# A change to a kernel

A Trainium2 kernel in raw Bass. Each change is traced through the code before it is run; then its result is given, and at the end why.

## The inputs

From the reference program:

~~~python
kernel_name = 'mk_cond_resid_d4_seqx_r2_4a7519'
~~~

The reference program's inputs, by name, type and shape:

~~~text
x: float32 [16, 512, 512]
cond_1024: float32 [16, 512]
itok_BxS_2_50255: int32 [16, 512]
L0_cond_conv_b: float32 [512]
L0_cond_Wp: float32 [512, 128]
L0_cond_bp: float32 [128]
L0_cond_Ws: float32 [512, 64]
L0_cond_bs: float32 [64]
L0_cond_A_log: float32 [64]
L0_cond_dt_log: float32 [64]
L0_cond_Wo: float32 [64, 512]
L0_cond_bo: float32 [512]
L1_cond_Wx: float32 [512, 2048]
L1_cond_Wh: float32 [512, 2048]
L1_cond_b: float32 [2048]
L2_cond_time_maa_k: float32 [512]
L2_cond_time_maa_r: float32 [512]
L2_cond_w_recept: float32 [512, 512]
L2_cond_w_key: float32 [16, 512, 1024]
L2_cond_w_value: float32 [16, 1024, 512]
~~~

## The kernel

This version passes the check below. Parts that the changes do not touch are left out, as marked.

~~~python
from contextlib import ExitStack
import concourse.bass as bass
from concourse import mybir
F32 = mybir.dt.float32
I32 = mybir.dt.int32
F32R = mybir.dt.float32r
ALU = mybir.AluOpType
ACT = mybir.ActivationFunctionType
AX = mybir.AxisListType
P = 128
B, T, D = 16, 512, 512
KD = D // P
H = 512
N_STATE = 64
TAPS = 16
# ... lines 16 to 18 left out
LSTEPS = 16
LTILE = LSTEPS * B
NLT = T // LSTEPS
HALO = (TAPS - 1) * B
WIN = HALO + LTILE
# ... lines 24 to 28 left out
HCOLS = 2 * P
NBLK = 4 * H // P
# ... lines 31 to 33 left out
class Carver:
    SLAB = 212800
    def __init__(self, nc, ctx):
        self.nc, self.top, self.last, self.made = nc, 0, 0, 0
        self.base = -(-nc.sbuf_base // 32) * 32
        ctx.enter_context(nc.sbuf_tensor("slab", [P, self.SLAB // 4], F32))
    def __call__(self, *shape, dt=F32, at=None):
# ... lines 41 to 43 left out
        self.last = self.top if at is None else at
        if at is None:
# ... lines 46 to 48 left out
        return self.nc.alloc_sbuf_tensor_at(f"buf{self.made}", [P, *shape], dt, offset=self.base + self.last)[:]
def build(nc, ins, out):
    x2_d = nc.dram_tensor("x2_scratch", (P, KD, B, T), F32, kind="Internal").ap()
    slot_d = nc.dram_tensor("slot_scratch", (NTOK,), I32, kind="Internal").ap()
    rows_d = nc.dram_tensor("expert_in_scratch", (E * CAP, D), F32, kind="Internal").ap()
    y_d = nc.dram_tensor("expert_out_scratch", (E * CAP + 1, D), F32, kind="Internal").ap()
    with ExitStack() as ctx:
        carve = Carver(nc, ctx)
        banks = [ctx.enter_context(nc.psum_tensor(f"bank{i}", [P, 512], F32)) for i in range(8)]
        ident = carve(P)
        cond = carve(KD, B)
        slot, place = carve(NTILE).bitcast(I32), carve(NTILE).bitcast(I32)
        keep = dict(ident=ident, cond=cond, slot=slot, place=place)
        base = carve.top
        recur_phase(nc, ctx, ins, carve, banks, keep, x2_d, slot_d, rows_d, y_d)
        carve.top = base
        expert_phase(nc, ctx, ins, carve, banks, keep, rows_d, y_d)
        carve.top = base
        finish_phase(nc, ctx, ins, carve, banks, keep, x2_d, y_d, out)
def recur_phase(nc, ctx, ins, carve, banks, keep, x2_d, slot_d, rows_d, y_d):
    ident, cond, slot, place = keep["ident"], keep["cond"], keep["slot"], keep["place"]
# ... lines 70 to 75 stand in the diff
    xw = [carve(LSTEPS, NBLK, B) for _ in range(2)]
    xw_at = carve.last - 4 * LSTEPS * NBLK * B
    window = carve(KD, WIN)
    center = carve(KD, LTILE)
    conv = carve(KD, LTILE)
    x1_hi, x1_lo = ([carve(KD, LTILE, dt=F32R) for _ in range(2)] for _ in range(2))
    stream = [carve(KD, B, 1 + LSTEPS) for _ in range(4)]
    zeros = carve(ZROWS * D, at=carve.last - 4 * KD * (B + LTILE))
    hist = carve(KD, LSTEPS * B)
    mix, rows = carve(KD, P), carve(D)
    wp, ws = carve(KD, 2 * N_STATE), carve(KD, N_STATE)
    wo_pair, wo_rest = carve(D, dt=F32R), carve(D, dt=F32R)
    bias, conv_b, maa_k, maa_last, maa_now = carve(NBLK), carve(KD), carve(KD), carve(KD), carve(KD)
    bp_b, bp_c, bs, a_log, dt_log = [carve(1)[0:N_STATE] for _ in range(5)]
    delta, decay = carve(1)[0:N_STATE], carve(1)[0:N_STATE]
    scratch = carve(8)[0:N_STATE]
    index = carve(1).bitcast(I32)
    decays = carve(B, LSTEPS)[0:N_STATE]
    c_gate, z_relu, z_abs = [carve(LTILE)[0:N_STATE] for _ in range(3)]
    drive, state = carve(B, LSTEPS)[0:N_STATE], carve(B, LSTEPS)[0:N_STATE]
    y = carve(LTILE)[0:N_STATE]
    y_pair, y_high = carve(LTILE, dt=F32R), carve(LTILE, dt=F32R)
    turned_g = [carve(8, 32) for _ in range(2)]
    wo = carve(D, at=carve.last - 4 * 8 * 32)
    pre = [carve(8, B) for _ in range(2)]
    gate = [carve(6, B) for _ in range(2)]
    gcand, cell, term_f, term_i, tanh_c = ([carve(2, B) for _ in range(2)] for _ in range(5))
    slot_i = carve(SEG).bitcast(I32)
    bo_rows, ones = mix.rearrange("p k n -> p (k n)"), rows[:, 0:LTILE]
    BO_HIGH, BO_LOW, OUT_ROWS = 64, 96, 97
    at = xw_at
    ids, hashed = carve(SEG, at=at).bitcast(I32), carve(SEG, at=at + 256).bitcast(I32)
# ... lines 108 to 114 stand in the diff
        (conv_b, ins["conv_b"]), (wp, ins["Wp"]), (ws, ins["Ws"]), (wo[0:N_STATE], ins["Wo"]),
        (wo[N_STATE:], ins["Wo"]), (bo_rows[BO_HIGH:BO_HIGH + 1], ins["bo"]), (bo_rows[BO_LOW:BO_LOW + 1], ins["bo"]), (bp_b, ins["bp"][0]), (bp_c, ins["bp"][1]), (bs, ins["bs"]),
        (a_log, ins["A_log"]), (dt_log, ins["dt_log"]), (maa_k, ins["maa_k"]), (bias, ins["b"])]
    small_loads = 16 * len(small)
    names = ["ids_landed", "cond_landed", "consts", "steps", "offsets_made", "slots_stored", "slots_landed",
             "small_landed", "wx_landed", "wh_landed", "zeros_made", "zero_stored", "wx_hi_ready", "wx_ready",
             "window_zeroed", "bufs_zeroed", "gate_zeroed", "rest_zeroed", "wo_high", "wo_ready", "y_ones", "y_made", "y_high_ready", "small_ready", "conv_done", "proj_part",
# ... lines 122 to 130 stand in the diff
    x_dram = ins["xT"]
    LOT, ENDS = 8, 4
    CONVS = KD * TAPS
    CONV_AT = [[0, 5, 10, 15, 18, 21, 24, 28, 32], [0, 5, 10, 13, 17, 20, 23, 27, 32]]
    PROJECT_AT, INPUTS_AT, PROJECT_NEXT_AT, OUTPUTS_AT = 1, (7, 14), 9, (10, 11)
    SOFT_AT, SCAN_AT, BLOCK_AT, SPLIT_AT, KEEP_X2_AT = 2, 4, (11, 12), (12, 13), (7, 15)
    SCALE_AT, MIX_AT, TURN_AT, ROWS_AT = (4, 9), (5, 10), (6, 13), (7, 14)
    LOW_AT = (13, 14)
    def tiles(eng, body):
        for n in range(ENDS):
            body(n, n // 2, n % 4, 4)
        with eng.Fori(1, (NLT - 2 * ENDS) // LOT + 1) as lot:
            for i in range(LOT):
                body(LOT * lot - (LOT - ENDS) + i, LOT // 2 * lot - (LOT - ENDS) // 2 + i // 2, i % 4, 4)
        for n in range(NLT - ENDS, NLT):
# ... lines 146 to 151 stand in the diff
        return slice(st * B, (st + 1) * B)
    with nc.Block() as block:
        @block.sync
        def _(sp):
            def load_center(m):
                if later(m, 1):
                    sp.wait_ge(s["x1_ready"], 2 * m)
# ... lines 159 to 179 stand in the diff
            src = slot_d.rearrange("(b c t) -> b t c", b=B, t=STEPS)
            for b in range(B):
                sp.dma_start(slot[b * STEPS:(b + 1) * STEPS, :], src[b], allow_slow_non_contiguous=True)\
                    .then_inc(s["slots_landed"], 16)
            sp.dma_start(place, slot_d.rearrange("(c p) -> p c", p=P), allow_slow_non_contiguous=True)\
                .then_inc(s["slots_landed"], 16)
            def tile(n, pair, four, ahead):
                if later(n, 1):
                    sp.wait_ge(s["x2_done"], 2 * n)
                    sp.sem_inc(s["sp_passed"], 1)
                    sp.dma_start(x2_d.rearrange("p c b t -> p (c b) t")[:, :, bass.ds((n - 1) * LSTEPS, LSTEPS)],
                                 stream[four - 1].rearrange("p c b t -> p (c b) t")[:, :, 1:])\
                        .then_inc(s["x2_stored"][(four + 1) % 2], 16)
                if ahead >= 4:
                    load_window(n + 4, 0)
                if ahead >= 3:
                    load_center(n + 3)
                if ahead >= 4:
                    load_window(n + 4, 1)
            tiles(sp, tile)
            sp.wait_ge(s["x2_done"], 2 * NLT)
            sp.dma_start(x2_d.rearrange("p c b t -> p (c b) t")[:, :, (NLT - 1) * LSTEPS:],
                         stream[3].rearrange("p c b t -> p (c b) t")[:, :, 1:])\
                .then_inc(s["x2_stored"][1], 16)
            for par in range(2):
                sp.wait_ge(s["x2_stored"][par], 16 * NLT // 2)
        @block.gpsimd
        def _(pool):
            g = nc.gpsimd
            g.memset(window[:, :, 0:HALO], 0.0).then_inc(s["window_zeroed"], 1)
            g.memset(ident, 0.0).then_inc(s["consts"], 1)
            g.memset(before, 0.0).then_inc(s["consts"], 1)
            g.memset(segment, 1.0).then_inc(s["consts"], 1)
            g.iota(expert_no, pattern=[[1, E], [0, SEG]], base=0, channel_multiplier=0,
                   allow_small_or_imprecise_dtypes=True).then_inc(s["consts"], 1)
            g.iota(slot_base, pattern=[[CAP, E], [0, SEG]], base=-1 - E * CAP, channel_multiplier=0,
                   allow_small_or_imprecise_dtypes=True).then_inc(s["consts"], 1)
            pool.wait_ge(s["consts"], 5)
            g.affine_select(out=ident, in_=ident, compare_op=ALU.not_equal, fill=1.0, base=0,
                            pattern=[[-1, P]], channel_multiplier=1).then_inc(s["consts"], 1)
            g.affine_select(out=before, in_=before, compare_op=ALU.is_ge, fill=1.0, base=0,
                            pattern=[[-1, P]], channel_multiplier=1).then_inc(s["consts"], 1)
            g.memset(segment[:, :, 0:1], 0.0).then_inc(s["consts"], 1)
# ... lines 223 to 228 left out
            pool.wait_ge(s["cond_landed"], 16)
            for hf in range(2):
                g.tensor_scalar(hist[:, two(hf), at_step(LSTEPS - 1)], cond[:, two(hf), :], 2.0, None, ALU.mult)\
                    .then_inc(s["h_ready"][hf], 1)
            g.memset(zeros, 0.0).then_inc(s["zeros_made"], 1)
            def scatter(m, u):
                r = 2 * m + u
                if later(m, 1) or u:
                    pool.wait_ge(s["scattered"], 16 * r)
                    pool.sem_inc(s["pool_passed"], 1)
                g.tensor_copy(index, slot[:, r:r + 1] if isinstance(r, int) else slot[:, bass.ds(r, 1)])\
                    .then_inc(s["index_ready"], 1)
                pool.wait_ge(s["index_ready"], r + 1)
                pool.wait_ge(s["rows_ready"], r + 1)
                pool.sem_inc(s["pool_passed"], 1)
                g.indirect_dma_start(out=rows_d, out_offset=bass.IndirectOffsetOnAxis(ap=index, axis=0),
                                     in_=rows, in_offset=None, bounds_check=E * CAP - 1,
                                     oob_is_err=False).then_inc(s["scattered"], 16)
            pool.wait_ge(s["zeros_made"], 1)
            pool.wait_ge(s["wh_landed"], 16)
# ... lines 249 to 252 left out
            g.tensor_scalar(stream[0][:, :, :, 0], cond, 2.0, None, ALU.mult).then_inc(s["halo_ready"], 1)
            def tile(n, pair, four, ahead):
                if later(n, 1):
                    pool.wait_ge(s["x2_done"], 2 * n)
                    pool.sem_inc(s["pool_passed"], 1)
                    g.tensor_copy(stream[four][:, :, :, 0], stream[four - 1][:, :, :, LSTEPS])\
                        .then_inc(s["halo_ready"], 1)
                    if isinstance(n, int) and n == 1:
                        pool.wait_ge(s["zero_stored"], 16 * (E * CAP // (ZROWS * P) + 1))
                        pool.wait_ge(s["slots_landed"], 16 * (B + 1))
                    for u in range(2):
                        scatter(n - 1, u)
            tiles(pool, tile)
            for u in range(2):
                scatter(NLT - 1, u)
            pool.wait_ge(s["scattered"], 16 * 2 * NLT)
        @block.tensor
# ... lines 270 to 288 stand in the diff
                if later(m, 1):
                    pe.wait_ge(s["x1_ready"], 2 * m - 1 + q)
                if q == 1 and later(m, 3):
                    pe.wait_ge(s["rows_ready"], 2 * (m - 3) + 1)
                for k in (2 * q, 2 * q + 1):
                    part = out_ps[q][:, (k - 2 * q) * LTILE:(k - 2 * q + 1) * LTILE]
                    mm(part, wo_pair[:, k * P:(k + 1) * P], y_pair, start=True, stop=False)
                    last = mm(part, wo_rest[0:OUT_ROWS, k * P:(k + 1) * P], y_high[0:OUT_ROWS], start=False, stop=True)
                last.then_inc(s["out_done"], 1)
            def turn_rows(m, u):
                r = 2 * m + u
                if later(m, 1) or u:
                    pe.wait_ge(s["rows_ready"], r)
                pe.wait_ge(s["mixed"], KD * (r + 1))
                for k in range(KD):
                    last = nc.tensor.transpose(rows_ps[:, k * P:(k + 1) * P], mix[:, k, :], ident)
                last.then_inc(s["rows_turned"], 1)
            def input_products(m, par, q):
                if q == 0:
                    pe.wait_ge(s["x1_split"], 2 * (m + 1))
                if later(m, 1) or q >= 2:
                    pe.wait_ge(s["xw_ready"], NBLK * m + q - 1)
                cols = slice(q * P, (q + 1) * P)
                for k in range(KD):
                    last = split_products(nc, xw_ps[q % 2][:, 0:LTILE], (wx_hi[:, k, cols], wx_lo[:, k, cols]),
                                          (x1_hi[par][:, k, :], x1_lo[par][:, k, :]), k == 0, k == KD - 1)
                last.then_inc(s["xw_summed"], 1)
            def recur(hf, ks, slot_at):
                for k in ks:
                    for j in range(KD):
                        last = mm(gate_ps[hf][32 * j:32 * j + B, 0:HCOLS], hist[:, k, at_step(slot_at)],
                                  wh[:, k, j * GCOLS + hf * HCOLS:j * GCOLS + (hf + 1) * HCOLS], start=k == 0,
                                  stop=k == KD - 1, skip_group_check=True)
                return last
            pe.wait_ge(s["consts"], 8)
            pe.wait_ge(s["steps"], 6)
            nc.tensor.matmul(psum_off[:, 0:E], before, count[:, :, SEG - 1], start=True,
                             stop=True).then_inc(s["offsets_made"], 1)
# ... lines 327 to 347 stand in the diff
            pe.wait_ge(s["wh_landed"], 16)
            pe.wait_ge(s["gate_zeroed"], 2)
            pe.wait_ge(s["h_ready"][0], 1)
            for hf in range(2):
                recur(hf, (0, 1), LSTEPS - 1)
            def tile(n, pair, four, ahead):
                for st in range(LSTEPS):
                    t = LSTEPS * n + st
                    pe.wait_ge(s["h_ready"][1], t + 1)
                    for hf in range(2):
                        recur(hf, (2, 3), (st - 1) % LSTEPS).then_inc(s["g_done"][hf], 1)
                    if ahead >= 1:
                        input_products(n + 1, (four + 1) % 2, st)
                    if ahead >= 2 and st == PROJECT_AT:
                        project(n + 2, 1)
                    if later(n, 1) and st in TURN_AT:
# ... lines 364 to 367 left out
                    if ahead >= 3 and st in INPUTS_AT:
                        inputs(n + 3, INPUTS_AT.index(st))
                    if ahead >= 2 and st in OUTPUTS_AT:
                        outputs(n + 2, OUTPUTS_AT.index(st))
                    if ahead >= 3 and st == PROJECT_NEXT_AT:
                        project(n + 3, 0)
                    if not (ahead == 0 and st == LSTEPS - 1):
                        pe.wait_ge(s["h_ready"][0], t + 2)
                        pe.wait_ge(s["turned"][1], t + 1)
# ... lines 377 to 382 left out
        def _(act):
            a = nc.scalar.activation
            def soft_first(m):
                act.wait_ge(s["proj_part"], 2 * m + 2)
                if later(m, 1):
                    act.wait_ge(s["y_made"], m)
                a(c_gate, proj_ps[N_STATE:2 * N_STATE, :], ACT.Tanh, bias=bp_c).then_inc(s["gate_c_ready"], 1)
                a(z_relu, proj_ps[0:N_STATE, :], ACT.Relu, bias=bp_b)
                a(z_abs, proj_ps[0:N_STATE, :], ACT.Abs, bias=bp_b).then_inc(s["soft_abs"], 1)
                act.wait_ge(s["soft_abs"], m + 1)
                a(z_abs, z_abs, ACT.Exp, scale=-1.0).then_inc(s["soft_exp"], 1)
            def soft_last(m):
                act.wait_ge(s["soft_exp"], m + 3)
                a(z_abs, z_abs, ACT.Ln, bias=1.0).then_inc(s["soft_ready"], 1)
            def state_high(m):
# ... lines 398 to 400 left out
                a(y_pair[0:N_STATE], y, ACT.Copy).then_inc(s["y_high_ready"], 1)
                a(y_high[0:N_STATE], y, ACT.Copy).then_inc(s["y_high_ready"], 1)
            def split_high(m, four, q):
                act.wait_ge(s["x1_ready"], 2 * m + q + 1)
                if later(m, 2):
                    act.wait_ge(s["xw_summed"], NBLK * (m - 1))
                a(x1_hi[four % 2][:, two(q), :].rearrange("p k (b t) -> p (k b) t", b=B),
                  stream[four][:, two(q), :, 1:].rearrange("p k b t -> p (k b) t"), ACT.Copy)\
                    .then_inc(s["x1_hi_ready"], 1)
            def keep_inputs(m, par, q):
                act.wait_ge(s["xw_summed"], NBLK * m + q + 1)
                a(xw[par][:, :, q, :], xw_ps[q % 2][:, 0:LTILE].rearrange("p (b t) -> p t b", b=B), ACT.Identity,
                  bias=bias[:, q:q + 1], scale=0.5).then_inc(s["xw_ready"], 1)
            def weigh_last(m, four, u):
                r = 2 * m + u
                if later(m, 1) or u:
                    act.wait_ge(s["rows_turned"], r)
                if not later(m, 1):
                    act.wait_ge(s["share_ready"], 2)
                act.wait_ge(s["halo_ready"], m + 1)
                act.wait_ge(s["x2_done"], r + 1)
                for k in range(KD):
                    a(mix[:, k, :].rearrange("p (b t) -> p b t", b=B), stream[four][:, k, :, 8 * u:8 * u + 8],
                      ACT.Copy, scale=maa_last[:, k:k + 1])\
                        .then_inc(s["weighed"], 1)
            def keep_rows(m, u):
                r = 2 * m + u
                act.wait_ge(s["rows_turned"], r + 1)
                if later(m, 1) or u:
                    act.wait_ge(s["scattered"], 16 * r)
                a(rows, rows_ps[:, :], ACT.Copy).then_inc(s["rows_ready"], 1)
            act.dma_start(ids, ins["ids"]).then_inc(s["ids_landed"], 16)
            act.wait_ge(s["rest_zeroed"], 1)
# ... lines 434 to 440 stand in the diff
            a(wo_pair, wo, ACT.Copy, scale=2.0).then_inc(s["wo_high"], 1)
            a(wo_rest[N_STATE:], bo_rows[N_STATE:], ACT.Copy, scale=2.0).then_inc(s["wo_high"], 1)
            for i, src in enumerate((dt_log, a_log)):
                a(scratch[:, i:i + 1], src, ACT.Abs).then_inc(s["small_ready"], 1)
            act.wait_ge(s["small_ready"], 2)
            for i in range(2):
                a(scratch[:, i:i + 1], scratch[:, i:i + 1], ACT.Exp, scale=-1.0).then_inc(s["soft_exp"], 1)
# ... lines 448 to 466 stand in the diff
                for st in range(LSTEPS):
                    t1 = LSTEPS * n + st + 1
                    for hf in range(2):
                        act.wait_ge(s["pre_ready"][hf], t1)
                        a(gate[hf], pre[hf][:, 0:6, :], ACT.Tanh, scale=0.5).then_inc(s["ifo_ready"][hf], 1)
                        a(gcand[hf], pre[hf][:, 6:8, :], ACT.Tanh).then_inc(s["g_ready"][hf], 1)
                        act.wait_ge(s["c_ready"][hf], t1)
                        a(tanh_c[hf], cell[hf], ACT.Tanh, scale=0.5).then_inc(s["tc_ready"][hf], 1)
                    if ahead >= 1:
                        keep_inputs(n + 1, (four + 1) % 2, st)
                    if ahead >= 2 and st == SOFT_AT:
                        soft_first(n + 2)
                    if ahead >= 2 and st == SOFT_AT + 1:
                        soft_last(n + 2)
                    if ahead >= 2 and st == SCAN_AT + 4:
                        state_high(n + 2)
                    if ahead >= 2 and st in SPLIT_AT:
                        split_high(n + 2, (four + 2) % 4, SPLIT_AT.index(st))
                    if later(n, 1) and st in SCALE_AT:
                        weigh_last(n - 1, (four - 1) % 4, SCALE_AT.index(st))
                    if later(n, 1) and st in ROWS_AT:
                        keep_rows(n - 1, ROWS_AT.index(st))
            tiles(act, tile)
            for u in range(2):
                weigh_last(NLT - 1, 3, u)
                keep_rows(NLT - 1, u)
        @block.vector
        def _(dve):
# ... lines 495 to 502 stand in the diff
                    i, k = o // 2, 2 * q + o % 2
                    src = window[:, k, i * B:i * B + LTILE]
                    if i == 0:
# ... lines 506 to 512 stand in the diff
            def add_soft(m):
                dve.wait_ge(s["soft_ready"], m + 1)
                v.tensor_tensor(z_relu, z_relu, z_abs, ALU.add).then_inc(s["bt_ready"], 1)
            def drive_of(m):
                dve.wait_ge(s["bt_ready"], m + 1)
                dve.wait_ge(s["u_part"], 2 * m + 2)
                v.scalar_tensor_tensor(out=drive.rearrange("p b t -> p t b"),
                                       in0=u_ps.rearrange("p (t b) -> p t b", b=B),
                                       scalar=bs, in1=z_relu.rearrange("p (t b) -> p t b", b=B), op0=ALU.add,
                                       op1=ALU.mult).then_inc(s["drive_ready"], 1)
            def scan(m):
                dve.wait_ge(s["drive_ready"], m + 1)
                v.scalar_tensor_tensor(out=drive[:, :, 0], in0=state[:, :, LSTEPS - 1], scalar=decay,
                                       in1=drive[:, :, 0], op0=ALU.mult, op1=ALU.add).then_inc(s["carry_added"], 1)
                dve.wait_ge(s["carry_added"], m + 1)
                v.tensor_tensor_scan(state.rearrange("p b t -> p (b t)"), decays.rearrange("p b t -> p (b t)"),
# ... lines 529 to 544 left out
            def add_block(m, pair, four, q):
                dve.wait_ge(s["center_landed"], 16 * (m + 1))
                dve.wait_ge(s["out_done"], 2 * m + q + 1)
                if q == 0 and isinstance(m, int) and m == 2:
                    dve.wait_ge(s["zero_stored"], 16 * (E * CAP // (ZROWS * P) + 1))
                if q == 0 and later(m, 4):
                    dve.wait_ge(s["x2_stored"][four % 2], 16 * (pair - 1))
                    dve.wait_ge(s["mixed"], 2 * KD * (m - 3))
                    dve.wait_ge(s["halo_ready"], m - 2)
                v.scalar_tensor_tensor(out=stream[four][:, two(q), :, 1:].rearrange("p k b t -> p (k b) t"),
                                       in0=center[:, two(q), :].rearrange("p k (b t) -> p (k b) t", b=B), scalar=2.0,
# ... lines 556 to 562 left out
            def split_low(m, four, q):
                dve.wait_ge(s["x1_hi_ready"], 2 * m + q + 1)
                v.tensor_tensor(x1_lo[four % 2][:, two(q), :].rearrange("p k (b t) -> p (k b) t", b=B),
                                stream[four][:, two(q), :, 1:].rearrange("p k b t -> p (k b) t"),
                                x1_hi[four % 2][:, two(q), :].bitcast(F32).rearrange("p k (b t) -> p (k b) t", b=B),
# ... lines 568 to 577 left out
            def turn(t1, hf):
                dve.wait_ge(s["g_done"][hf], t1)
                v.transpose(turned_g[hf].rearrange("p g b -> p (g b)"), gate_ps[hf][:, 0:HCOLS])\
                    .then_inc(s["turned"][hf], 1)
            def add_inputs(t1, hf, par, st):
                dve.wait_ge(s["turned"][hf], t1)
                v.scalar_tensor_tensor(out=pre[hf], in0=turned_g[hf][:, :, 0:B], scalar=0.5,
                                       in1=xw[par][:, st, 8 * hf:8 * hf + 8, :], op0=ALU.mult,
                                       op1=ALU.add).then_inc(s["pre_ready"][hf], 1)
            def new_cell(t1, hf):
                dve.wait_ge(s["ifo_ready"][hf], t1)
                v.scalar_tensor_tensor(out=term_f[hf], in0=gate[hf][:, 2:4, :], scalar=1.0, in1=cell[hf], op0=ALU.add,
                                       op1=ALU.mult).then_inc(s["terms_ready"][hf], 1)
                dve.wait_ge(s["g_ready"][hf], t1)
                v.scalar_tensor_tensor(out=term_i[hf], in0=gate[hf][:, 0:2, :], scalar=1.0, in1=gcand[hf], op0=ALU.add,
                                       op1=ALU.mult).then_inc(s["terms_ready"][hf], 1)
                dve.wait_ge(s["terms_ready"][hf], 2 * t1)
                v.scalar_tensor_tensor(out=cell[hf], in0=term_f[hf], scalar=0.5, in1=term_i[hf], op0=ALU.mult,
                                       op1=ALU.add).then_inc(s["c_ready"][hf], 1)
            def new_hidden(t1, hf, st):
                dve.wait_ge(s["tc_ready"][hf], t1)
                v.scalar_tensor_tensor(out=hist[:, two(hf), at_step(st)], in0=gate[hf][:, 4:6, :], scalar=1.0,
# ... lines 600 to 613 left out
            dve.wait_ge(consts, 8)
# ... lines 615 to 642 left out
            dve.wait_ge(s["cond_landed"], 16)
            dve.wait_ge(s["window_zeroed"], 1)
            for q in range(2):
                convolve(0, q, 0, CONVS // 2)
# ... lines 647 to 656 left out
            v.tensor_scalar(decay, scratch[:, 3:4], -1.0, 1.0, ALU.mult, ALU.add).then_inc(s["small_ready"], 1)
            dve.wait_ge(s["small_ready"], 8)
            dve.wait_ge(s["bufs_zeroed"], 5)
            flat = decays.rearrange("p b t -> p (b t)")
            v.tensor_scalar(flat, flat, decay, None, ALU.mult).then_inc(s["small_ready"], 1)
            dve.wait_ge(s["small_ready"], 9)
            def split_wx(k):
                dve.wait_ge(s["wx_hi_ready"], k + 1)
                v.tensor_tensor(wx_lo[:, k, :], wx_raw[:, k, :], wx_hi[:, k, :].bitcast(F32),
                                ALU.subtract).then_inc(s["wx_ready"], 1)
            for k in range(2):
                split_wx(k)
            for i in range(5):
                state_part(0, i)
            for k in range(2, KD):
                split_wx(k)
            for q in range(2):
# ... lines 674 to 681 stand in the diff
            for q in range(2):
                add_block(1, 0, 1, q)
            for q in range(2):
                split_low(1, 1, q)
            convolve(2, 1, 0, CONVS // 2)
            def tile(n, pair, four, ahead):
                for st in range(LSTEPS):
                    t1 = LSTEPS * n + st + 1
                    q = st // 8
                    first, last = CONV_AT[q][st % 8:st % 8 + 2] if ahead >= 3 else (0, 0)
                    turn(t1, 0)
                    if st == 0:
                        dve.wait_ge(s["xw_ready"], NBLK * (n + 1))
                    add_inputs(t1, 0, four % 2, st)
                    turn(t1, 1)
                    new_cell(t1, 0)
                    add_inputs(t1, 1, four % 2, st)
                    new_hidden(t1, 0, st)
                    if last > first:
                        convolve(n + 3, q, first, first + 1)
                    new_cell(t1, 1)
                    if last > first:
                        convolve(n + 3, q, first + 1, first + 2)
                    new_hidden(t1, 1, st)
                    if last > first:
                        convolve(n + 3, q, first + 2, last)
# ... lines 708 to 720 left out
def split_products(nc, out, left, right, first, last):
    nc.tensor.matmul(out, left[0], right[0], start=first, stop=False)
    nc.tensor.matmul(out, left[0], right[1], start=False, stop=False)
    return nc.tensor.matmul(out, left[1], right[0], start=False, stop=last)
def expert_phase(nc, ctx, ins, carve, banks, keep, rows_d, y_d):
    ident = keep["ident"]
# ... lines 727 to 737 left out
    t_ps, h_ps, y_ps = banks[0:2], banks[2:6], banks[6:8]
    names = ["turned", "xT_hi_ready", "xT_ready", "h_summed", "relu_ready", "square_ready", "hid_hi_ready",
# ... lines 740 to 752 left out
    def later(e, n):
        return not (isinstance(e, int) and e < n)
    def is_last(e):
        return isinstance(e, int) and e == E - 1
    with nc.Block() as block:
        @block.sync
        def _(sp):
            def load_rows(e, par):
                if later(e, 2):
                    sp.wait_ge(s["turned"], KD * (e - 1))
                src = rows_d[bass.ds(e * CAP, CAP), :].rearrange("(a p) d -> p a d", p=P)
                sp.dma_start(rows[par], src).then_inc(landed[par], 16)
            load_rows(0, 0)
            def one(e, par):
                if later(e, 1):
                    sp.wait_ge(s["wk_ready"], KD * e)
                sp.dma_start(wk_raw, ins["wk"][:, bass.ds(e * KD, KD), :]).then_inc(s["wk_landed"], 16)
                if not is_last(e):
                    load_rows(e + 1, 1 - par)
                if later(e, 1):
                    sp.wait_ge(s["wv_ready"], KF * e)
                sp.dma_start(wv_raw, ins["wv"][:, bass.ds(e * KF, KF), :]).then_inc(s["wv_landed"], 16)
            experts(sp, one)
# ... lines 776 to 785 left out
        def _(pe):
            def turn(e, par, k):
                pe.wait_ge(landed[par], 16 * (e // 2 + 1) if isinstance(e, int) else 8 * (e - par) + 16)
                if later(e, 1) or k >= 2:
                    pe.wait_ge(s["xT_ready"], KD * e + k - 1)
                for a in range(NS):
                    last = nc.tensor.transpose(t_ps[k % 2][:, a * P:(a + 1) * P],
                                               rows[par][:, a, k * P:(k + 1) * P], ident)
                last.then_inc(s["turned"], 1)
            for k in range(KD):
                turn(0, 0, k)
            def one(e, par):
                pe.wait_ge(s["xT_ready"], KD * (e + 1))
                for f in range(KF):
# ... lines 800 to 802 left out
                    for k in range(KD):
                        if f == 0:
                            pe.wait_ge(s["wk_ready"], KD * e + k + 1)
                        last = split_products(nc, h_ps[f % 4][:, :], (wk_hi[:, k, cols], wk_lo[:, k, cols]),
                                              (xT_hi[par][:, k, :], xT_lo[par][:, k, :]), k == 0, k == KD - 1)
                    last.then_inc(s["h_summed"], 1)
                    if f >= TURN_FROM and f < TURN_FROM + KD and not is_last(e):
                        turn(e + 1, 1 - par, f - TURN_FROM)
                for a in range(NS):
# ... lines 812 to 814 left out
                    for f in range(KF):
# ... lines 816 to 818 left out
                        last = split_products(nc, y_ps[a % 2][:, :], (hid_hi[:, f, cols], hid_lo[:, f, cols]),
                                              (wv_hi[:, f, :], wv_lo[:, f, :]), f == 0, f == KF - 1)
                    last.then_inc(s["y_summed"], 1)
            experts(pe, one)
        @block.scalar
        def _(act):
            def split_wk(e):
# ... lines 826 to 828 left out
                for k in range(KD):
                    nc.scalar.activation(wk_hi[:, k, :], wk_raw[:, k, :], ACT.Copy).then_inc(s["wk_hi_ready"], 1)
            split_wk(0)
            def one(e, par):
# ... lines 833 to 835 left out
                for f in range(KF):
# ... lines 837 to 844 left out
                    nc.scalar.activation(wv_hi[:, f, :], wv_raw[:, f, :], ACT.Copy).then_inc(s["wv_hi_ready"], 1)
                if not is_last(e):
                    split_wk(e + 1)
                for a in range(NS):
# ... lines 849 to 853 left out
                    nc.scalar.activation(y[a % 2], y_ps[a % 2][:, :], ACT.Copy).then_inc(s["y_ready"], 1)
            experts(act, one)
        @block.vector
        def _(dve):
            v = nc.vector
            def split_x(e, par, k):
                dve.wait_ge(s["turned"], KD * e + k + 1)
# ... lines 861 to 889 left out
def finish_phase(nc, ctx, ins, carve, banks, keep, x2_d, y_d, out):
    ident, cond, place = keep["ident"], keep["cond"], keep["place"]
    RING, NC = 6, T // P
# ... lines 893 to 908 left out
    r_ps, t_ps, pi = banks[0:2], banks[2:6], banks[6:8]
    names = ["maa_landed", "weights_landed", "halo_ready", "share_ready", "weighed", "xr_ready",
             "r_summed", "gate_ready", "turned",
# ... lines 912 to 921 left out
    with nc.Block() as block:
        @block.sync
        def _(sp):
            def load(i):
                if i >= RING:
                    sp.wait_ge(s["final_ready"], i - RING + 1)
                sp.dma_start(stream[i % RING][:, :, 1:], x2_d[:, :, i, :]).then_inc(landed[i % RING], 16)
            sp.dma_start(maa_r, ins["maa_r"]).then_inc(s["maa_landed"], 16)
            load(0)
            sp.dma_start(wr, ins["wr"]).then_inc(s["weights_landed"], 16)
            for i in range(1, RING):
                if i >= 3:
                    sp.wait_ge(s["weighed"], KD * (i - 2))
                load(i)
            for i in range(B):
                sp.wait_ge(s["final_ready"], i + 1)
                sp.dma_start(out.rearrange("p (k b t) -> p k b t", k=KD, b=B)[:, :, i, :], final).then_inc(stored, 16)
                if i + RING < B:
                    load(i + RING)
            sp.wait_ge(stored, 16 * B)
        @block.gpsimd
        def _(pool):
            g = nc.gpsimd
            def gather(i):
                for c in range(NC):
                    if i >= 2:
                        pool.wait_ge(s["turned"], KD * (i - 1))
                        pool.sem_inc(s["halo_passed"], 1)
                    at = NC * i + c
                    g.indirect_dma_start(out=rows[i % 2][c], out_offset=None, in_=y_d,
                                         in_offset=bass.IndirectOffsetOnAxis(ap=place[:, at:at + 1], axis=0)
# ... lines 953 to 960 left out
            g.iota(places, pattern=[[1, T + 1]], base=0, channel_multiplier=0,
# ... lines 962 to 978 left out
        def _(pe):
            def receptance(i):
                pe.wait_ge(s["xr_ready"], KD * (i + 1))
                for m in range(KD):
                    if i >= 1 or m >= 2:
                        pe.wait_ge(s["gate_ready"], KD * i + m - 1)
                    for k in range(KD):
                        last = nc.tensor.matmul(r_ps[m % 2][:, 0:T], wr[:, k, m * P:(m + 1) * P], xr[i % 2][:, k, :],
                                                start=k == 0, stop=k == KD - 1)
                    last.then_inc(s["r_summed"], 1)
            def turn(i):
                for c in range(NC):
                    pe.wait_ge(gathered[NC * (i % 2) + c], 16 * (i // 2 + 1))
                for k in range(KD):
                    if i >= 1:
                        pe.wait_ge(s["gated_ready"], KD * (i - 1) + k + 1)
                    for c in range(NC):
                        last = nc.tensor.transpose(t_ps[k][:, c * P:(c + 1) * P],
                                                   rows[i % 2][c][:, k * P:(k + 1) * P], ident)
                    last.then_inc(s["turned"], 1)
# ... lines 999 to 1010 left out
        def _(act):
            a = nc.scalar.activation
            def weigh_last(i):
                act.wait_ge(landed[i % RING], 16 * (i // RING + 1))
                act.wait_ge(s["halo_ready"], i + 1)
                for k in range(KD):
                    if i >= 1:
                        act.wait_ge(s["xr_ready"], KD * (i - 1) + k + 1)
                    a(weighed[:, k, :], stream[i % RING][:, k, 0:T], ACT.Copy, scale=maa_last[:, k:k + 1])\
                        .then_inc(s["weighed"], 1)
            def open_gate(i, first, last):
                for m in range(first, last):
# ... lines 1023 to 1025 left out
                    a(gate[i % 2][:, m, :], r_ps[m % 2][:, 0:T], ACT.Tanh, scale=0.5).then_inc(s["gate_ready"], 1)
# ... lines 1027 to 1033 left out
            def exponent(i):
                act.wait_ge(s["inv_ready"], i + 1)
                for k in range(KD):
                    if i >= 1 or k >= 2:
                        act.wait_ge(s["cum_ready"], KD * i + k - 1)
                    a(pi[k % 2][:, 0:T], ax[i % 2][:, k, 0:T], ACT.Exp, scale=column(inv, i, k),
                      accum_out=column(pi_sum, i, k)).then_inc(s["pi_ready"], 1)
            def take_sides(i):
# ... lines 1042 to 1044 left out
                for k in range(KD):
                    a(side[:, k, :], cum[i % 2][:, k, :], ACT.Sign, scale=-BELOW_ONE, bias=column(limit, i, k),
# ... lines 1047 to 1069 left out
        def _(dve):
# ... lines 1071 to 1078 left out
            def combine(i):
                for k in range(KD):
                    u = KD * i + k
                    dve.wait_ge(s["gate_ready"], u + 1)
                    dve.wait_ge(s["turned"], u + 1)
# ... lines 1084 to 1147 left out
def kernel(**inputs):
# ... lines 1149 to 1151 left out
    a = {k: _np.asarray(v) for k, v in inputs.items()}
# ... lines 1153 to 1162 left out
    arrays = {
# ... lines 1164 to 1167 left out
        "Wh": spread(row_gates(a["L1_cond_Wh"])), "Wx": spread(column_gates(a["L1_cond_Wx"])),
        "b": column_gates(a["L1_cond_b"]).reshape(NBLK, P).T,
        "Wp": spread(a["L0_cond_Wp"]), "Ws": spread(a["L0_cond_Ws"]), "Wo": spread(a["L0_cond_Wo"], 1),
        "conv_b": spread(a["L0_cond_conv_b"]), "bo": spread(a["L0_cond_bo"]), "bp": a["L0_cond_bp"],
# ... lines 1172 to 1179 left out
    ins = {k: nc.dram_tensor("in_" + k, v.shape, mybir.dt.from_np(v.dtype), kind="ExternalInput").ap()
           for k, v in arrays.items()}
    for k in ("xT", "xB"):
        ins[k] = ins[k].rearrange("c p n -> p c n")
    for k in ("condT", "Wh", "Wx", "Wp", "Ws", "wr", "wk", "wv"):
        ins[k] = ins[k].rearrange("(k p) n -> p k n", p=P)
    ins["bo"] = ins["bo"].rearrange("(o n) -> o n", o=1)
    for k in ("conv_b", "maa_k", "maa_r"):
        ins[k] = ins[k].rearrange("(k p) -> p k", p=P)
    for k in ("bs", "A_log", "dt_log"):
        ins[k] = ins[k].rearrange("(p o) -> p o", o=1)
    ins["bp"] = ins["bp"].rearrange("(h p o) -> h p o", h=2, o=1)
    out = nc.dram_tensor("out_0", (P, KD * B * T), F32, kind="ExternalOutput").ap()
    with nc.allow_non_contiguous_dma(reason="a few per-feature parameter columns"):
        build(nc, ins, out)
# ... lines 1195 to 1197 left out
~~~

## The check

Each version is built for the chip and then run in the instruction-level simulator with its race detector on. The run must end, and the outputs must be finite and agree with the reference within bounds. A version can fail by a data race, a semaphore race, a deadlock, NaN or inf, wrong values, a read of memory that it has not written, or a refusal by the build. The simulator fills memory that was never written with NaN and refuses most reads of bytes that still belong to an earlier tile.

## Change 1, to the kernel above

~~~diff
--- before.py
+++ after.py
@@ -70,6 +70,7 @@
     taps = cond
     SEG = NTOK // P
     wh = carve(KD, 4 * H)
+    diag = carve(TAPS * KD, P, at=carve.last)
     wx_lo = carve(KD, 4 * H, dt=F32R)
     wx_raw = carve(KD, 4 * H, at=carve.last)
     wx_hi = carve(KD, 4 * H, dt=F32R)
@@ -108,7 +109,9 @@
     expert, slot_f = carve(SEG, at=at + 512), carve(SEG, at=at + 768)
     before, offset = carve(P, at=at + 1024), carve(E, at=at + 1536)
     expert_no, slot_base, onehot, segment, count = (carve(E, SEG, at=at + 2048 + 4096 * i) for i in range(5))
+    window1 = carve(KD, WIN, at=at + 2048 + 4096 * 5)
     gate_ps, xw_ps = banks[0:2], banks[2:4]
+    conv_ps = [banks[2 + k // 2][:, k % 2 * LTILE:(k % 2 + 1) * LTILE] for k in range(KD)]
     proj_ps, u_ps = banks[4][:, 0:LTILE], banks[5][0:N_STATE, 0:LTILE]
     out_ps, rows_ps, psum_off = banks[6:8], banks[7], banks[7]
     small = [
@@ -122,9 +125,9 @@
              "u_part", "gate_c_ready", "soft_abs", "soft_exp", "soft_ready", "bt_ready", "drive_ready",
              "carry_added", "state_ready", "y_ready", "out_done", "x1_ready", "x1_hi_ready", "x1_split",
              "xw_summed", "xw_ready", "x2_done", "halo_ready", "share_ready", "weighed", "mixed",
-             "rows_turned", "rows_ready", "index_ready", "scattered", "pool_passed", "sp_passed", "center_landed"]
+             "rows_turned", "rows_ready", "index_ready", "diag_ready", "conv1_summed", "conv1_ready", "scattered", "pool_passed", "sp_passed", "center_landed"]
     s = {n: ctx.enter_context(nc.semaphore("rc_" + n)) for n in names}
-    halves = ["window_landed", "x2_stored", "g_done", "turned", "pre_ready", "ifo_ready", "g_ready", "terms_ready",
+    halves = ["window_landed", "window1_landed", "x2_stored", "g_done", "turned", "pre_ready", "ifo_ready", "g_ready", "terms_ready",
               "c_ready", "tc_ready", "h_ready"]
     for n in halves:
         s[n] = [ctx.enter_context(nc.semaphore(f"rc_{n}{i}")) for i in range(2)]
@@ -146,6 +149,8 @@
             body(n, n // 2, n % 4, min(4, NLT - 1 - n))
     def later(n, first):
         return not (isinstance(n, int) and n < first)
+    def by_vector(m):
+        return m if isinstance(m, int) and m == 0 else m - 1
     def two(q):
         return slice(2 * q, 2 * q + 2)
     def at_step(st):
@@ -159,21 +164,25 @@
                     sp.sem_inc(s["sp_passed"], 1)
                 sp.dma_start(center, ins["xB"][:, :, bass.ds(m * LTILE, LTILE)]).then_inc(s["center_landed"], 16)
             def load_window(m, q):
-                sp.wait_ge(s["conv_done"], CONVS * (m - 1) + CONVS // 2 * (q + 1))
+                sp.wait_ge(s["conv_done"], CONVS * (m - 2) + CONVS // 2 * (q + 1))
                 sp.sem_inc(s["sp_passed"], 1)
-                sp.wait_ge(s["u_part"], 2 * (m - 1) + q + 1)
+                sp.wait_ge(s["u_part"], q + 1 if isinstance(m, int) and m == 2 else 2 * (m - 1) + q + 1)
                 sp.sem_inc(s["sp_passed"], 1)
                 sp.dma_start(window[:, two(q), :], x_dram[:, two(q), bass.ds(m * LTILE - HALO, WIN)])\
                     .then_inc(s["window_landed"][q], 16)
             sp.dma_start(cond, ins["condT"]).then_inc(s["cond_landed"], 16)
             for q in range(2):
                 sp.dma_start(window[:, two(q), HALO:], x_dram[:, two(q), 0:LTILE]).then_inc(s["window_landed"][q], 16)
+            for q in range(2):
+                sp.dma_start(window1[:, two(q), :], x_dram[:, two(q), LTILE - HALO:2 * LTILE])\
+                    .then_inc(s["window1_landed"][q], 16)
             load_center(0)
-            for m in range(1, 4):
-                for q in range(2):
-                    load_window(m, q)
-                if m < 3:
-                    load_center(m)
+            for q in range(2):
+                load_window(2, q)
+            for m in range(1, 3):
+                load_center(m)
+            for q in range(2):
+                load_window(3, q)
             sp.wait_ge(s["steps"], 13)
             sp.dma_start(slot_d.rearrange("(p i) -> p i", p=P), slot_i).then_inc(s["slots_stored"], 16)
             sp.wait_ge(s["slots_stored"], 16)
@@ -270,19 +279,34 @@
         def _(pe):
             mm = nc.tensor.matmul
             def project(m, q):
-                pe.wait_ge(s["conv_done"], CONVS * m + CONVS // 2 * (q + 1))
+                if isinstance(m, int) and m == 1:
+                    pe.wait_ge(s["conv1_ready"], 2 * (q + 1))
+                else:
+                    pe.wait_ge(s["conv_done"], CONVS * by_vector(m) + CONVS // 2 * (q + 1))
                 if q == 0 and later(m, 1):
                     pe.wait_ge(s["soft_abs"], m)
                 for k in (2 * q, 2 * q + 1):
                     last = mm(proj_ps, wp[:, k, :], conv[:, k, :], start=k == 0, stop=k == KD - 1)
                 last.then_inc(s["proj_part"], 1)
             def inputs(m, q):
-                pe.wait_ge(s["window_landed"][q], 16 * (m + 1))
+                second = isinstance(m, int) and m == 1
+                if second:
+                    pe.wait_ge(s["window1_landed"][q], 16)
+                else:
+                    pe.wait_ge(s["window_landed"][q], 16 * (by_vector(m) + 1))
                 if q == 0 and later(m, 1):
                     pe.wait_ge(s["drive_ready"], m)
                 for k in (2 * q, 2 * q + 1):
-                    last = mm(u_ps, ws[:, k, :], window[:, k, HALO:], start=k == 0, stop=k == KD - 1)
+                    last = mm(u_ps, ws[:, k, :], (window1 if second else window)[:, k, HALO:], start=k == 0,
+                              stop=k == KD - 1)
                 last.then_inc(s["u_part"], 1)
+            def convolve1(k):
+                pe.wait_ge(s["window1_landed"][k // 2], 16)
+                for i in range(TAPS):
+                    pe.wait_ge(s["diag_ready"], TAPS * k + i + 1)
+                    last = mm(conv_ps[k], diag[:, TAPS * k + i, :], window1[:, k, i * B:i * B + LTILE],
+                              start=i == 0, stop=i == TAPS - 1)
+                last.then_inc(s["conv1_summed"], 1)
             def outputs(m, q):
                 pe.wait_ge(s["y_high_ready"], 2 * m + 2)
                 pe.wait_ge(s["y_ready"], m + 1)
@@ -327,21 +351,29 @@
             pe.wait_ge(s["small_landed"], small_loads)
             pe.wait_ge(s["y_ones"], 1)
             pe.wait_ge(s["wo_ready"], 2)
-            for q in range(2):
-                project(0, q)
-                inputs(0, q)
+            convolve1(0)
+            project(0, 0)
+            inputs(0, 0)
+            convolve1(1)
+            convolve1(2)
+            project(0, 1)
+            inputs(0, 1)
+            convolve1(3)
             pe.wait_ge(s["steps"], 7)
             for q in range(2):
                 outputs(0, q)
             for q in range(2):
                 inputs(1, q)
+            for q in range(2):
+                project(1, q)
             pe.wait_ge(s["wx_ready"], KD)
-            for q in range(NBLK):
+            pe.wait_ge(s["conv1_ready"], KD)
+            for q in range(NBLK // 2):
                 input_products(0, 0, q)
             for q in range(2):
-                project(1, q)
-            for q in range(2):
                 outputs(1, q)
+            for q in range(NBLK // 2, NBLK):
+                input_products(0, 0, q)
             for q in range(2):
                 inputs(2, q)
             project(2, 0)
@@ -434,7 +466,6 @@
             for dst, src in small:
                 act.dma_start(dst, src).then_inc(s["small_landed"], 16)
             act.dma_start(wx_raw, ins["Wx"]).then_inc(s["wx_landed"], 16)
-            act.dma_start(wh, ins["Wh"]).then_inc(s["wh_landed"], 16)
             act.wait_ge(s["small_landed"], small_loads)
             act.wait_ge(s["rest_zeroed"], 2)
             a(y_high[N_STATE:], ones[N_STATE:], ACT.Copy).then_inc(s["y_ones"], 1)
@@ -448,19 +479,31 @@
             act.wait_ge(s["soft_exp"], 2)
             for i in range(2):
                 a(scratch[:, i:i + 1], scratch[:, i:i + 1], ACT.Ln, bias=1.0).then_inc(s["small_ready"], 1)
+            act.wait_ge(s["consts"], 8)
+            act.wait_ge(s["cond_landed"], 16)
+            for k in range(KD):
+                for i in range(TAPS):
+                    a(diag[:, TAPS * k + i, :], ident, ACT.Copy, scale=taps[:, k, i:i + 1]).then_inc(s["diag_ready"], 1)
             act.wait_ge(s["wx_landed"], 16)
             for k in range(KD):
                 a(wx_hi[:, k, :], wx_raw[:, k, :], ACT.Copy).then_inc(s["wx_hi_ready"], 1)
             soft_first(0)
             soft_last(0)
             state_high(0)
+            act.wait_ge(s["proj_part"], 2)
+            for k in range(KD):
+                act.wait_ge(s["conv1_summed"], k + 1)
+                a(conv[:, k, :], conv_ps[k], ACT.Identity, bias=conv_b[:, k:k + 1]).then_inc(s["conv1_ready"], 1)
+            act.dma_start(wh, ins["Wh"]).then_inc(s["wh_landed"], 16)
             for q in range(2):
                 split_high(0, 0, q)
-            for q in range(NBLK):
-                keep_inputs(0, 0, q)
             soft_first(1)
             soft_last(1)
+            for q in range(NBLK // 2 - 2):
+                keep_inputs(0, 0, q)
             state_high(1)
+            for q in range(NBLK // 2 - 2, NBLK):
+                keep_inputs(0, 0, q)
             for q in range(2):
                 split_high(1, 1, q)
             def tile(n, pair, four, ahead):
@@ -495,8 +538,9 @@
             v = nc.vector
             steps, consts = s["steps"], s["consts"]
             def convolve(m, q, first, last):
+                base = CONVS * by_vector(m) + CONVS // 2 * q
                 if first == 0:
-                    dve.wait_ge(s["window_landed"][q], 16 * (m + 1))
+                    dve.wait_ge(s["window_landed"][q], 16 * (by_vector(m) + 1))
                     if later(m, 1):
                         dve.wait_ge(s["proj_part"], 2 * (m - 1) + q + 1)
                 for o in range(first, last):
@@ -506,7 +550,7 @@
                         v.tensor_scalar(conv[:, k, :], src, taps[:, k, 0:1], conv_b[:, k:k + 1], ALU.mult,
                                         ALU.add).then_inc(s["conv_done"], 1)
                     else:
-                        dve.wait_ge(s["conv_done"], CONVS * m + CONVS // 2 * q + o - 1)
+                        dve.wait_ge(s["conv_done"], base + o - 1)
                         v.scalar_tensor_tensor(out=conv[:, k, :], in0=src, scalar=taps[:, k, i:i + 1],
                                                in1=conv[:, k, :], op0=ALU.mult,
                                                op1=ALU.add).then_inc(s["conv_done"], 1)
@@ -674,8 +718,6 @@
                 add_block(0, 0, 0, q)
             for q in range(2):
                 split_low(0, 0, q)
-            for q in range(2):
-                convolve(1, q, 0, CONVS // 2)
             convolve(2, 0, 0, CONVS // 2)
             for i in range(5):
                 state_part(1, i)
~~~

### Trace

1. Hunks in diff order.
   - `diag` is carved over `wh`.
   - `window1` is carved at `xw_at` + 22528. `conv_ps` gives four 256-column halves of banks 2 and 3.
   - New semaphores are `diag_ready`, `conv1_summed`, `conv1_ready` and the pair `window1_landed`.
   - `by_vector(m)` maps 0 to 0 and every other m to m - 1.
   - SP: `load_window` thresholds change, `window1` loads are added, and the prologue order becomes windows 2, centers 1 and 2, window 3.
   - PE: `project` and `inputs` branch on m == 1, `convolve1` is added, and the prologue is reordered.
   - ACT: the `wh` DMA moves later, 64 diagonal copies and 4 evacuations into `conv` are added, and `keep_inputs(0, ...)` is split around `state_high(1)`.
   - DVE: `convolve` counts by `by_vector`, and `convolve(1, ...)` is removed.

2. Space of `diag`. `wh` holds 4·2048·4 = 32768 bytes per partition and `diag` 64·128·4 = 32768, an exact fit. `carve(..., at=carve.last)` leaves `last` equal to the start of `wh`, and `wx_lo` is then taken from the top. Does the later `wh` DMA overwrite a diagonal still being read? It is issued after the ACT loop waits `conv1_summed` up to 4. `convolve1(3)` is the last reader, and its increment sits on its last matmul, so the bytes are free.

3. Space of `window1`. Each `xw` is 16·16·16·4 = 16384 bytes, so the pair covers offsets 0 to 32768. The five routing buffers end at 2048 + 5·4096 = 22528. `window1` takes 4·496·4 = 7936 bytes and ends at 30464, inside `xw[1]`. The first printed writer of `xw[1]` is `keep_inputs(1, 1, 0)` in tile 0, behind `xw_summed` 17. PE sums that after `convolve1` and `inputs(1, q)` in its own order, and matmuls complete in that order. The DMA reads columns 16 to 511 of `xT`, which is in bounds.

4. Window 2 loads early. For m = 2 the waits are `conv_done` 32(q+1) and `u_part` q+1. Those counts come from `convolve(0, q)` and `inputs(0, q)`, the only readers of window 0. The Pool memset of the halo precedes them through `window_zeroed`. For m = 3: `conv_done` 64 + 32(q+1) and `u_part` 5 or 6, which means `inputs(2, q)`. A middle m = 10 waits `conv_done` 512 + 32(q+1), where vector tiles 0, 2, ..., 9 give 9·64 = 576 in all. `window_landed` at m is 16·m, since window 1 no longer counts there. The counts agree.

5. `conv` buffer. ACT overwrites it after `proj_part` 2, so `project(0, 1)` has read it. `project(1, q)` waits `conv1_ready` 2(q+1). `convolve(2, q)` waits `proj_part` 3 + q, so it follows `project(1, q)` and the ACT writes. `conv_b` is covered by the earlier `small_landed` wait on ACT, `taps` by `cond_landed` and `ident` by `consts` 8.

6. Could the prologue deadlock?
   - PE runs `convolve1(0)` as `diag_ready` rises, and ACT makes all 64 diagonals before `soft_first(0)`, needing nothing from PE.
   - `outputs(0)` needs `state_high(0)`, which is before the evacuations. `project(1)` needs the evacuations, which follow `conv1_summed` 4, already issued.
   - `input_products(0, 0, 7)` needs `xw_ready` 6. ACT issues exactly q = 0..5 before `state_high(1)`.
   - `outputs(1)` needs `y_high_ready` 4 from `state_high(1)`, and DVE reaches state part 1 after `convolve(2, 0)`, which needs `proj_part` 3.
   - `input_products` q = 8 needs `xw_ready` 7, given after `state_high(1)` by q = 6, whose sum is already made.
   - SP's center 2 needs `x1_ready` 4 from `add_block(1)`, which needs center 1 and `out_done`. Window 3 then follows `inputs(2)`.
   - Pool's `wh_landed` wait holds the first `halo_ready`, which the printed prologue never awaits. No cycle appears.

7. Accumulation flags. `convolve1(1)` starts a group in bank 2 after `convolve1(0)` stopped there. The Trainium skill's PSUM page says a start clears written-bits over the bank, not data. Group 0 is complete by then, so its sums survive. The same holds for groups 2 and 3 in bank 3. One matmul writes 256 fp32 columns, half a bank, and the operands are fp32 from SBUF.

8. Banks 2 and 3 between engines. ACT runs `act.wait_ge(s["proj_part"], 2)` and then, per k, `conv1_summed` k+1. PE order is convolve1(0), project(0,0), inputs(0,0), convolve1(1), convolve1(2), project(0,1), inputs(0,1), convolve1(3). So `proj_part` 2 implies groups 0, 1 and 2 are finished.
   - k = 0, 1: bank 2 has no writer left until `input_products(0, 0, 0)`, which waits `conv1_ready` 4.
   - k = 2: ACT waits only `conv1_summed` 3, true before `project(0, 1)`, and reads `banks[3][:, 0:256]`. PE's `convolve1(3)` writes `banks[3][:, 256:512]` on all 128 partitions.
   - k = 3: waits 4, so it follows the writes.

9. Does anything else order the k = 2 read after `convolve1(3)`? ACT comes from `soft_first(0)`, `soft_last(0)` and `state_high(0)`. Three lines of `state_high` are left out. The DVE chain visible behind it, `drive_of(0)`, needs `u_part` 2, signalled by `inputs(0, 1)`, just before `convolve1(3)`. PE's next signal after `convolve1(3)` is from `outputs(0)`, which itself waits `y_high_ready` 2, so it cannot feed `state_high(0)`. No printed semaphore puts group 3 ahead of the read.

10. Is it harmful when the columns are disjoint? The Trainium skill's PSUM page states that a TensorE write and a ScalarE read of one bank and quadrant at once collide, at disjoint columns too, with wrong data for the reader, and that guards must go by bank. Can they overlap in time? Group 3 is sixteen fp32 matmuls of 256 columns. ACT's path from `proj_part` 2 crosses a handful of short ACT and DVE operations plus two evacuations. An overlap is possible but not certain.

11. Semaphore races: `diag_ready`, `conv1_summed` and `conv1_ready` each have one incrementing engine. Each `window1_landed` half has a single DMA and is awaited at the full 16. These close.

12. Weighing. Counts, aliases and order hold everywhere except bank 3, where the ACT read of `conv_ps[2]` and the PE writes of `conv_ps[3]` have no edge between them. The forecast is a data race of the PSUM bank kind. The doubt is whether the detector judges by bank or by bytes, and whether the schedule makes the two meet.

Verdict before the run: it fails with a data race (chance of passing: 42 in 100).

### Result

The version failed with a data race.

~~~text
PsumBankConflict: PSUM bank conflict (core 0): Activation READ(bank3) and the earlier PE WRITE(bank3) both use PSUM bank 3, partitions 0-31, and nothing orders them: the earlier instruction is PE instruction #73 and engine Activation is only synchronized with PE instructions through #57.
Prior Instruction I-1362 :  PE Matmult wait:S[rc_diag_ready]>=64 out=[dt.float32@bank3_set+256:[[512, 128], [1, 256]]] in=[dt.float32@buf83_131_set+1728:[[1984, 128], [1, 256]], dt.float32@buf6_54_set+8064:[[8192, 128], [1, 128]]] start_tensor_calc=False stop_tensor_calc=True tile_size=(128, 128) tile_position=(0, 0)  update:S[rc_conv1_summed]++1
Current Instruction I-14967 : ACT Activation wait:S[rc_conv1_summed]>=3 out=[dt.float32@buf14_62_set+512:[[1024, 128], [1, 256]]] in=[dt.float32@bank3_set:[[512, 128], [1, 256]], dt.float32@buf32_80_set+2:[[4, 128], [1, 1]], 1, 0] func=ActivationFunctionType.Identity  update:S[rc_conv1_ready]++1
~~~

## Trying a fix

Steps 8 to 10 found this. Activation I-14967 reads `conv_ps[2]` after `conv1_summed` 3; PE I-1362, #73, writes `conv_ps[3]` at bank3+256. The 16 matmuls of group 3 lie beyond #57. Both groups of a bank must be summed before either is read: 2, 2, 4, 4.

~~~diff
--- before.py
+++ after.py
@@ -493,5 +493,5 @@
             act.wait_ge(s["proj_part"], 2)
             for k in range(KD):
-                act.wait_ge(s["conv1_summed"], k + 1)
+                act.wait_ge(s["conv1_summed"], 2 * (k // 2) + 2)
                 a(conv[:, k, :], conv_ps[k], ACT.Identity, bias=conv_b[:, k:k + 1]).then_inc(s["conv1_ready"], 1)
             act.dma_start(wh, ins["Wh"]).then_inc(s["wh_landed"], 16)
~~~

The read for k = 2 now follows the fourth `conv1_summed`, which sits on the last write to bank 3. PE reaches it needing only diagonals and windows already supplied, so no cycle arises, and `input_products` still waits for all four evacuations. No space or total changes. The remaining risk is a fault hidden behind this stop, such as the later `wh` DMA over `diag`, whose only guard is a wait carried by an Activation, or the left-out lines. Chance of passing: 82 in 100.

The patched version passed the check.

The run confirms that order by bank cures the fault; the patched version was not run on a chip. It gives up only the overlap of the k = 2 evacuation with `convolve1(3)`, since `proj_part` 2 already implied the wait of 2. The forecast's "whose only guard is a wait carried by an Activation" miscounts: the k = 2 and k = 3 Activations now both wait for four.

## Why change 1 failed

The rule is PSUM order by bank, from the Trainium skill's PSUM page: a column split inside a bank separates no engines.

On a chip the fault can do harm, as that page says of a TensorE write and a ScalarE read of one bank and quadrant. Whether the two would meet in time is not shown.

These lines are new. The earlier kernel gave each `xw_ps` bank one group at a time, behind `xw_ready`.

The trace in hindsight. Steps 8 and 9 decided it and hold. Step 8 found that the wait at k = 2 leaves `convolve1(3)` free in the same bank. Step 9 ruled out a hidden edge through `state_high(0)`, though three of its lines are left out, because the tensor queue's next signal comes from `outputs(0)`, which itself waits on `y_high_ready`. Step 12's doubt about the detector is settled: it judges by bank and objects to the missing order, columns disjoint or not. The pass of the patched version shows no second fault behind this one.

To carry over. When two accumulation groups are packed into halves of one PSUM bank, check that the wait before reading the first half also covers the matmuls writing the second half, or that those matmuls wait for that read, because between two engines order is owed per bank and 32-partition quadrant, and not per column.
